# A change to a kernel

A Trainium2 kernel in raw Bass. Each change is traced through the code before it is run; then its result is given, and at the end why.

## The inputs

From the reference program:

~~~python
kernel_name = 'mk_xattn_ffn_d2_seqx_r8_6976c0'
~~~

The reference program's inputs, by name, type and shape:

~~~text
x: float32 [32, 128, 128]
ctx_1024: float32 [32, 120, 128]
mask_Bx1xSxS2_ik0: int32 [32, 1, 128, 120]
L0_xattn_Wq: float32 [128, 128]
L0_xattn_Wk: float32 [128, 128]
L0_xattn_Wv: float32 [128, 128]
L0_xattn_gru_wih: float32 [384, 128]
L0_xattn_gru_whh: float32 [384, 128]
L0_xattn_gru_bih: float32 [384]
L0_xattn_gru_bhh: float32 [384]
L0_xattn_slot_norm_w: float32 [128]
L0_xattn_input_norm_w: float32 [128]
L0_ffn_W_router: float32 [8, 128]
L0_ffn_b_router: float32 [8]
L0_ffn_experts_inter: float32 [8, 128, 512]
L0_ffn_experts_out: float32 [8, 512, 128]
L1_xattn_W_Q: float32 [128, 128]
L1_xattn_W_K: float32 [128, 128]
L1_xattn_W_V: float32 [128, 128]
L1_xattn_W_O: float32 [128, 128]
L1_ffn_Wr: float32 [128, 8]
L1_ffn_br: float32 [8]
L1_ffn_W1: float32 [8, 128, 512]
L1_ffn_b1: float32 [8, 512]
L1_ffn_W2: float32 [8, 512, 128]
L1_ffn_b2: float32 [8, 128]
~~~

## The kernel

This version passes the check below. Parts that the changes do not touch are left out, as marked.

~~~python
from contextlib import ExitStack
import concourse.bass as bass
from concourse import mybir
F32 = mybir.dt.float32
BF16 = mybir.dt.bfloat16
I32 = mybir.dt.int32
ALU = mybir.AluOpType
ACT = mybir.ActivationFunctionType
AX = mybir.AxisListType.X
B, S, D = 32, 128, 128
M = 120
G = 4
SLOTS = 2
NG = B // G // SLOTS
ITERS = 3
E, HID = 8, 512
HC = HID // 128
# ... lines 18 to 23 stand in the diff
BIG = 1.0e30
EPS_LN, EPS_RMS = 1e-5, 1e-6
STOP = 9
def build(nc, t, out):
    ctx = ExitStack()
    with ctx:
        def sb(name, shape, dt=F32, of=ctx):
            return of.enter_context(nc.sbuf_tensor(name, shape, dt))
        def sem(name):
# ... lines 33 to 39 stand in the diff
        ident = sb("ident", [128, 128])
        ident_bf = sb("ident_bf", [128, 128], BF16)
        ones_bf = sb("ones_bf", [128, 128], BF16)
# ... lines 43 to 49 stand in the diff
        raw = sb("raw", [128, 11, D])
        wqk = sb("wqk", [128, 2, D])
# ... lines 52 to 65 left out
        hs = sb("hs", [128, B, D])
        ye = sb("ye", [128, E * CT, D])
        yg = [sb(f"yg{s}", [128, 2, D]) for s in range(SLOTS)]
        pick = [sb(f"pick{s}", [128, 2], I32) for s in range(SLOTS)]
        lg = sb("lg", [128, B, E])
        gate = sb("gate", [128, 2, B])
        slot_i = sb("slot_i", [128, 2, B], I32)
        def per(name, shape, dt=F32, of=ctx):
            return [sb(f"{name}{s}", shape, dt, of) for s in range(SLOTS)]
        gt = sb("gt", [128, B, E])
        ge = sb("ge", [128, B, E])
        gw = sb("gw", [128, B, E])
        gm = [sb(f"gm{k}", [128, E, B]) for k in range(2)]
        gmb = sb("gmb", [128, E, B], BF16)
# ... lines 80 to 85 left out
        base = [sb(f"base{l}", [128, E, B]) for l in range(2)]
        base_i = sb("base_i", [128, E, B], I32)
        sl = [sb(f"sl{k}", [128, B]) for k in range(2)]
        xe = per("xe", [128, CT, D])
        xeT = per("xeT", [128, CAP0])
# ... lines 91 to 97 stand in the diff
        cT = per("cT", [128, G, M], of=early)
        g_s = per("g_s", [128, G, M], of=early)
        v_s = per("v_s", [M, G, D + 1], of=early)
        vr_s = per("vr_s", [M, G, D + 1], of=early)
        st = per("st", [128, G * 6], of=early)
# ... lines 103 to 116 left out
        ex = per("ex", [M, G, S], of=early)
        upT = per("upT", [128, G * S], of=early)
        tr = per("tr", [128, G * S], of=early)
        tz = per("tz", [128, G * S], of=early)
        qn = per("qn", [128, G * S], of=early)
# ... lines 122 to 154 stand in the diff
        setup_ev = sem("setup_ev")
        setup_m = sem("setup_m")
        setup_done = sem("setup_done")
        zeroed = sem("zeroed")
        stored = sem("stored")
        F = {k: sem(f"f_{k}") for k in
             ("d dd ex pos posr tot slot scat w0 w1 in0 in1 T Tev h hevD hevA y yevD yevA out").split()}
        route_steps = [0]
# ... lines 163 to 183 stand in the diff
        NWD = 19
        def occ(i, it, s, per_turn=ITERS):
            return i * (per_turn * SLOTS) + it * SLOTS + s + 1
        def occ1(i, s):
            return i * SLOTS + s + 1
# ... lines 189 to 206 stand in the diff
            for k, name in enumerate(("L0_xattn_Wv", "L1_xattn_W_Q", "L1_xattn_W_K", "L1_xattn_W_V", "L1_xattn_W_O")):
                at = (W_V, W_QQ, W_KK, W_VV, W_OO)[k]
# ... lines 209 to 227 left out
            with sp.Fori(1, NG) as i:
                for s in range(SLOTS):
                    sp.wait_ge(A["f_lgev"], occ1(i - 1, s))
# ... lines 231 to 265 stand in the diff
            def step(i, s):
                b, v, turn = batch_of(i, s, 3)
                if inside(b) and (not isinstance(b, int) or b >= SLOTS):
                    sp.wait_ge(C["T"], b - 1)
                    sp.wait_ge(C["mb"], b - 1)
# ... lines 271 to 277 stand in the diff
            sp.wait_ge(stored, 16 * (B // G))
        @block.gpsimd
        def _(pool):
            pool.memset(ident[:, :], 0.0).then_inc(k_pool, 1)
            pool.memset(ones_bf[:, :], 1.0).then_inc(k_pool, 1)
            pool.memset(minus_half[:, :], -0.5).then_inc(k_pool, 1)
            pool.memset(eps_ln[:, :], EPS_LN).then_inc(k_pool, 1)
            pool.memset(eps_rms[:, :], EPS_RMS).then_inc(k_pool, 1)
            pool.memset(ones_row[:, :], 1.0).then_inc(k_pool, 1)
            for s in range(SLOTS):
                pool.memset(v_s[s][:, :, D:D + 1], 1.0).then_inc(k_pool, 1)
            pool.wait_ge(k_pool, 8)
            pool.affine_select(out=ident[:, :], in_=ident[:, :], compare_op=ALU.not_equal, fill=1.0,
                               base=0, pattern=[[-1, 128]], channel_multiplier=1).then_inc(k_pool, 1)
            pool.affine_select(out=before[:, :], in_=ones_bf[:, :], compare_op=ALU.is_gt, fill=0.0,
                               base=0, pattern=[[1, 128]], channel_multiplier=-1).then_inc(k_pool, 1)
            pool.iota(base_i[:, :, :], pattern=[[CAP0, E], [0, B]], base=0, channel_multiplier=0).then_inc(k_pool, 1)
# ... lines 295 to 301 stand in the diff
            pool.wait_ge(k_pool, 15)
            pool.memset(chain[:, :, 0:1], 0.0).then_inc(k_pool, 1)
            for e in range(E):
                pool.memset(eight[:, :, e:e + 1], float(E - e)).then_inc(k_pool, 1)
            for s in range(SLOTS):
# ... lines 307 to 312 stand in the diff
                pool.wait_ge(A[s_src], n)
                pool.tensor_tensor(mid[0:rows, :], src, eps[0:rows, :], ALU.add).then_inc(A[s_mid], 1)
                pool.wait_ge(A[s_mid], n)
                pool.tensor_tensor(dst[0:rows, :], mid[0:rows, :], minus_half[0:rows, :], ALU.pow).then_inc(A[s_dst], 1)
            with pool.Fori(0, NG) as i:
# ... lines 318 to 323 left out
                for it in range(ITERS):
# ... lines 325 to 327 left out
                    for s in range(SLOTS):
# ... lines 329 to 331 left out
                        pool.tensor_scalar(tz[s][:, :], tz[s][:, :], 0.5, 0.5, ALU.mult, ALU.add).then_inc(A["i_z2"], 1)
# ... lines 333 to 336 left out
                        pool.tensor_tensor(uu[s][:, :], uu[s][:, :], tz[s][:, :], ALU.mult).then_inc(A["i_v"], 1)
                        pool.wait_ge(A["i_v"], n)
                        pool.wait_ge(A["i_z"], n)
                        pool.tensor_tensor(sT[s][:, :], uu[s][:, :], nn[s][:, :], ALU.add).then_inc(A["i_s"], 1)
# ... lines 341 to 343 left out
                for s in range(SLOTS):
                    n = occ1(i, s)
                    pool.wait_ge(A["f_x"], n)
# ... lines 347 to 372 stand in the diff
                pool.wait_ge(C[s_src], n)
                pool.tensor_tensor(mid[:, :], src[:, 1:2], eps_ln[:, 0:1], ALU.add).then_inc(C[s_mid], 1)
                pool.wait_ge(C[s_mid], n)
                pool.tensor_tensor(dst[:, :], mid[:, :], minus_half[:, 0:1], ALU.pow).then_inc(C[s_dst], 1)
            def step(i, s):
                b, v, turn = batch_of(i, s, -3)
                if inside(b):
                    pool.wait_ge(C["ln2"], b + 1)
                    pool.tensor_copy(hs[:, bass.ds(b, 1), :], hb[v][:, :].unsqueeze(1)).then_inc(C["keep"], 1)
                b, v, turn = batch_of(i, s, 3)
                if inside(b):
                    pool.to_reg(b)
# ... lines 385 to 409 stand in the diff
            act.wait_ge(setup_T, 1)
            for j in range(4):
                act.activation(wT[:, j, :], bank[0][:, j * D:(j + 1) * D], ACT.Identity,
# ... lines 413 to 420 left out
            act.activation(mT[:, :], bank[3][:, 128:256], ACT.Identity, scale=win[:, 0:1]).then_inc(setup_ev, 1)
            with act.Fori(0, NG) as i:
# ... lines 423 to 436 left out
                for it in range(ITERS):
# ... lines 438 to 456 left out
                    for s in range(SLOTS):
                        n = occ(i, it, s)
                        act.wait_ge(A["i_uT"], n)
                        act.activation(upT[s][:, :], bank[4 * s + 2][:, :], ACT.Identity).then_inc(A["i_uTev"], 1)
# ... lines 461 to 469 left out
                        act.activation(nn[s][:, :], qn[s][:, :], ACT.Tanh, bias=gbi[:, 2:3]).then_inc(A["i_n"], 1)
                for s in range(SLOTS):
# ... lines 472 to 487 stand in the diff
                            act.activation(hT[s][:, c, CAP0 // 2:CAP0], bank[3 + 2 * (c % 2)][:, 0:CAP0 // 2],
                                           ACT.Relu, **bias).then_inc(f["hevA"], 1)
# ... lines 490 to 495 stand in the diff
                if inside(b):
                    act.wait_ge(C["nm"], b * 4 + g + 1)
                    for j in range(HG):
                        h = HG * g + j
                        last = act.activation(pr[v][:, h, :], bank[g][:, j * M:(j + 1) * M], ACT.Exp, bias=nm[v][:, h:h + 1],
                                              accum_out=den[v][:, h:h + 1])
                    last.then_inc(C["ex"], 1)
            def keep_pT(i, s, g):
                b, v, turn = batch_of(i, s, -1)
                if inside(b):
                    act.wait_ge(C["pt"], b * 4 + g + 1)
                    act.activation(pT[v][:, g * 512:(g + 1) * 512], bank[4 + g % 2][0:M, :], ACT.Identity).then_inc(C["pev"], 1)
            def step(i, s):
                exponentials(i, s, 0)
                b, v, turn = batch_of(i, s, -2)
                if inside(b):
                    act.wait_ge(C["pv"], b + 1)
                    act.activation(oT[v][:, :], bank[7][:, 0:S], ACT.Identity).then_inc(C["oTev"], 1)
                keep_pT(i, s, 0)
                b, v, turn = batch_of(i, s, -3)
                if inside(b):
                    act.wait_ge(C["T2"], b + 1)
                    act.activation(hbT[v][:, :], bank[6][:, 0:S], ACT.Identity).then_inc(C["T2ev"], 1)
                exponentials(i, s, 1)
                keep_pT(i, s, 1)
                b, v, turn = batch_of(i, s, 1)
                if inside(b):
                    act.wait_ge(C["T"], b + 1)
                    act.activation(caT[v][:, :], bank[6][:, 0:M], ACT.Identity)
                    act.activation(haT[v][:, :], bank[6][:, D:2 * D], ACT.Identity).then_inc(C["Tev"], 1)
                exponentials(i, s, 2)
                keep_pT(i, s, 2)
                b0, v0, turn0 = batch_of(i, s, 0)
                if inside(b) or inside(b0):
                    act.wait_ge(C["kqv"], b + 1)
                if inside(b):
                    act.activation(kT[v][:, :], bank[6][:, 0:M], ACT.Identity)
                    last = act.activation(qT[v][:, :], bank[6][:, D:2 * D], ACT.Identity)
                if inside(b0):
                    last = act.activation(blocks(va[v0]), bank[6][0:M, 2 * D:3 * D].rearrange("p (h d) -> p h d", h=H), ACT.Identity)
                if inside(b) or inside(b0):
                    last.then_inc(C["kqev"], 1)
# ... lines 538 to 544 stand in the diff
            pe.wait_ge(k_pool, K_POOL)
            for j in range(11):
                pe.transpose(bank[j // 4][:, (j % 4) * D:(j % 4 + 1) * D], raw[:, j, :], ident[:, :])
            pe.transpose(bank[3][:, 0:E], small[:, :], ident[0:E, 0:E])
# ... lines 549 to 551 left out
            with pe.Fori(0, NG) as i:
# ... lines 553 to 640 left out
                for s in range(SLOTS):
                    n = occ1(i, s)
                    b0, b1, b2, b3 = bank[4 * s:4 * s + 4]
                    pe.wait_ge(A["f_T2ev"], n)
# ... lines 645 to 673 stand in the diff
                        for r in range(CT):
                            o = bank[6 + r // 4][:, (r % 4) * D:(r % 4 + 1) * D]
                            if l:
                                pe.matmul(o, ones_row[:, :], b2r[:, bass.ds((i * SLOTS + s) * D, D)], start=True, stop=False)
                            for c in range(HC):
# ... lines 679 to 684 stand in the diff
                if inside(b):
                    if g == 0:
                        pe.wait_ge(C["kb"], b + 1)
                        pe.wait_ge(C["mb"], b + 1)
                    if not isinstance(b, int) or b:
                        pe.wait_ge(C["ex"], b * 4 + g - 3)
# ... lines 691 to 694 left out
            def turned(i, s, g):
                b, v, turn = batch_of(i, s, -1)
                if inside(b):
                    pe.wait_ge(C["norm"], b * 4 + g + 1)
                    for h in range(HG):
                        last = pe.transpose(bank[4 + g % 2][0:M, h * S:(h + 1) * S], pr[v][:, HG * g + h, :], ident[:, :])
                    last.then_inc(C["pt"], 1)
            def products(i, s, k, g):
                b, v, turn = batch_of(i, s, k)
# ... lines 704 to 712 left out
            def step(i, s):
# ... lines 714 to 719 left out
                turned(i, s, 0)
                if inside(b3):
# ... lines 722 to 731 stand in the diff
                        pe.wait_ge(C["lgev"], b3 + 1)
                    pe.wait_ge(C[f"in{v1}"], 32 * (turn1 + 1))
                    pe.wait_ge(C["ln"], b1 + 1)
                    pe.transpose(bank[6][:, 0:M], ca[v1][:, :], ident[0:M, 0:M])
                    pe.transpose(bank[6][:, D:2 * D], ha[v1][:, :], ident[:, :]).then_inc(C["T"], 1)
                scores(i, s, 2)
                turned(i, s, 2)
                if inside(b1):
                    pe.wait_ge(C["Tev"], b1 + 1)
# ... lines 741 to 751 left out
                if inside(b2):
                    if inside(b1) or inside(b0):
                        pe.wait_ge(C["kqev"], b1 + 1)
                    elif inside(b3):
                        pe.wait_ge(C["lgev"], b3 + 1)
                    pe.wait_ge(C["oTev"], b2 + 1)
# ... lines 758 to 764 stand in the diff
            dve.tensor_tensor(gb2[:, :], gbi[:, 0:2], gbh[:, 0:2], ALU.add).then_inc(setup_m, 1)
            dve.wait_ge(setup_m, 1)
            dve.tensor_scalar(gb2[:, :], gb2[:, :], 0.5, None, ALU.mult).then_inc(setup_m, 1)
            dve.tensor_scalar(wslot[:, :], wslot[:, :], float(D) ** -0.5, None, ALU.mult).then_inc(setup_m, 1)
            dve.wait_ge(setup_m, 3)
            dve.wait_ge(k_pool, K_POOL)
            dve.tensor_reduce(band[:, :], ident[:, :].rearrange("p (c j d) -> p j c d", j=HG, d=DK), AX.XY, ALU.add).then_inc(setup_m, 1)
            def ln(src, s, n, st_n, mv_n, rr_n, ln_n):
# ... lines 773 to 776 left out
                dve.wait_ge(k_pool, K_POOL)
# ... lines 778 to 871 left out
            def route(l, logits_n):
# ... lines 873 to 875 left out
                def step(ins):
                    steps[0] += 1
                    ins.then_inc(f["dd"], 1)
                    dve.wait_ge(f["dd"], steps[0])
# ... lines 880 to 905 left out
                dve.tensor_copy(gx[:, :], g1[:, :]).then_inc(f["pos"], 1)
                dve.wait_ge(f["posr"], l + 1)
                pos = bank[0][:, 0:E * B].rearrange("p (e b) -> p e b", e=E)
                tot = bank[1][:, 0:E * B].rearrange("p (e b) -> p e b", e=E)
# ... lines 910 to 917 left out
                dve.tensor_scalar(gv[:, :, :], gp[:, :, :], cap, float(2 * ROWS), ALU.is_ge, ALU.mult).then_inc(f["tot"], 1)
                step(dve.tensor_tensor(gp[:, :, :], gp[:, :, :], base[l][:, :, :], ALU.add))
                step(dve.tensor_tensor(gp[:, :, :], gp[:, :, :], gv[:, :, :], ALU.add))
                for k in range(2):
                    step(dve.tensor_tensor(gv[:, :, :], gp[:, :, :], gm[k][:, :, :], ALU.mult))
                    step(dve.tensor_reduce(sl[k][:, :], by_batch(gv), AX.X, ALU.add))
                    step(dve.tensor_tensor(gw[:, :, :], ge[:, :, :], by_batch(gm[k]), ALU.mult))
                    step(dve.tensor_reduce(g1[:, :], gw[:, :, :], AX.X, ALU.add))
# ... lines 926 to 932 stand in the diff
            def experts_dve(l):
                f = F
                with dve.Fori(0, E // SLOTS) as i:
# ... lines 936 to 949 left out
            def scaled(k, b, v, x):
                return dict(in0=yg[v][:, k, :], scalar=gate[:, k, bass.ds(b, 1)], in1=x, op0=ALU.mult, op1=ALU.add)
            def kept(b):
                return xs[:, bass.ds(b, 1), :].rearrange("p a d -> p (a d)")
# ... lines 954 to 961 left out
            def maxima(i, s, g):
                b, v, turn = batch_of(i, s, 0)
# ... lines 964 to 970 left out
                    dve.tensor_scalar(nm[v][:, hd], mxa[v][:, hd], -BIG / 10, -1.0, ALU.max, ALU.mult).then_inc(C["nm"], 1)
            def normalised(i, s, k, g):
                b, v, turn = batch_of(i, s, k)
# ... lines 974 to 977 left out
                    dve.tensor_scalar(dg[v][:, hd], den[v][:, hd], 1.0e-30, None, ALU.max).then_inc(C["den"], 1)
# ... lines 979 to 983 left out
            def step(i, s):
                maxima(i, s, 0)
                b, v, turn = batch_of(i, s, -3)
                if inside(b):
                    dve.wait_ge(C["mv2"], b + 1)
                    dve.wait_ge(C["rr2"], b + 1)
                    dve.tensor_scalar(hb[v][:, :], kept(b), mvb[v][:, 0:1], rsb[v][:, :],
                                      ALU.subtract, ALU.mult).then_inc(C["ln2"], 1)
                normalised(i, s, -1, 3)
                maxima(i, s, 1)
                if inside(b):
                    dve.wait_ge(C["lg"], b + 1)
                    dve.tensor_tensor(lg[:, bass.ds(b, 1), :], bank[6][:, 0:E].unsqueeze(1),
                                      br[1][:, :].unsqueeze(1), ALU.add).then_inc(C["lgev"], 1)
                normalised(i, s, 0, 0)
                b, v, turn = batch_of(i, s, 1)
                if inside(b):
                    dve.wait_ge(C[f"in{v}"], 32 * (turn + 1))
                    dve.tensor_scalar(mb[v][:, :], mk[v][:, :], 0.0, -BIG, ALU.is_equal, ALU.mult).then_inc(C["mb"], 1)
                b2, v2, turn2 = batch_of(i, s, 2)
                if inside(b2):
                    dve.wait_ge(C[f"g{v2}"], 32 * (turn2 + 1))
                    dve.scalar_tensor_tensor(out=kept(b2), **scaled(0, b2, v2, kept(b2))).then_inc(C["x1"], 1)
                    dve.wait_ge(C["x1"], b2 + 1)
                    dve.scalar_tensor_tensor(out=kept(b2), **scaled(1, b2, v2, kept(b2))).then_inc(C["x2"], 1)
                    stats(b2, sta[v2], mva[v2], "x2", "st", "mv")
                maxima(i, s, 2)
                normalised(i, s, 0, 1)
                maxima(i, s, 3)
                if inside(b):
                    dve.wait_ge(C["kqev"], b + 1)
                    dve.tensor_tensor(kb[v][:, :, :], kT[v][:, :].unsqueeze(1).to_broadcast([128, HG, M]),
                                      band[:, :].unsqueeze(2).to_broadcast([128, HG, M]), ALU.mult).then_inc(C["kb"], 1)
                b, v, turn = batch_of(i, s, -2)
                if inside(b):
                    dve.wait_ge(C["w"], b + 1)
                    dve.tensor_tensor(kept(b), bank[6][:, 0:D], kept(b), ALU.add).then_inc(C["x3"], 1)
                    stats(b, stb[v], mvb[v], "x3", "st2", "mv2")
                normalised(i, s, 0, 2)
                if inside(b2):
                    dve.wait_ge(C["mv"], b2 + 1)
                    dve.wait_ge(C["rr"], b2 + 1)
                    dve.tensor_scalar(ha[v2][:, :], kept(b2), mva[v2][:, 0:1], rsa[v2][:, :],
                                      ALU.subtract, ALU.mult).then_inc(C["ln"], 1)
            route(0, B // G)
# ... lines 1029 to 1042 stand in the diff
        'L0_ffn_experts_out', 'L1_xattn_W_Q', 'L1_xattn_W_K', 'L1_xattn_W_V', 'L1_xattn_W_O', 'L1_ffn_Wr',
        'L1_ffn_br', 'L1_ffn_W1', 'L1_ffn_b1', 'L1_ffn_W2', 'L1_ffn_b2']
# ... lines 1045 to 1059 left out
~~~

## The check

Each version is built for the chip and then run in the instruction-level simulator with its race detector on. The run must end, and the outputs must be finite and agree with the reference within bounds. A version can fail by a data race, a semaphore race, a deadlock, NaN or inf, wrong values, a read of memory that it has not written, or a refusal by the build. The simulator fills memory that was never written with NaN and refuses most reads of bytes that still belong to an earlier tile. The race detector takes semaphore waits and drains, with what follows from them, as order. Queue order serves between TensorE's matmuls and transposes, except in the row-tile case below; on another engine it does not order a compute instruction's write after an earlier compute instruction's read, whatever the distance. It also counts as data races, when nothing orders them, two engines on one PSUM bank and 32-partition quadrant, reads included; two matmuls from different row tiles of one tiling mode into one bank and quadrant; and two Pool instructions in which different Q7 cores both read or both write the same 16 partitions, the cores being counted from each operand's start partition. A wait on an engine's compute instruction covers its earlier compute instructions. Most reads of SBUF or PSUM bytes last written under another tensor's name are refused, padding included.

## Change 1, to the kernel above

~~~diff
--- before.py
+++ after.py
@@ -18,6 +18,8 @@
 CAP0 = 640
 CAP1 = 20
 ROWS = E * CAP0
+ROWS1 = E * CAP1
+HR = ROWS1 // 2
 CT = CAP0 // 128
 H, DK = 16, 8
 HG = 4
@@ -33,7 +35,7 @@
             return ctx.enter_context(nc.semaphore(name))
         def sems(names):
             return {n: sem("s_" + n) for n in names.split()}
-        rows_d = [nc.dram_tensor(f"rows{l}", [ROWS, D], F32, kind="Internal").ap() for l in range(2)]
+        rows_d = nc.dram_tensor("rows", [ROWS, D], F32, kind="Internal").ap()
         res_d = [nc.dram_tensor(f"res{l}", [ROWS, D], F32, kind="Internal").ap() for l in range(2)]
         bank = [ctx.enter_context(nc.psum_tensor(f"bank{i}", [128, 512], F32)) for i in range(8)]
         bank4 = None
@@ -43,7 +45,7 @@
         before = sb("before", [128, 128], BF16)
         ones_row = sb("ones_row", [1, 128])
         band = sb("band", [128, HG])
-        iota_e = sb("iota_e", [128, E])
+        iota_row = sb("iota_row", [128, ROWS1])
         minus_half = sb("minus_half", [128, G])
         eps_ln = sb("eps_ln", [128, G])
         eps_rms = sb("eps_rms", [128, G])
@@ -91,7 +93,8 @@
         w1 = per("w1", [128, HID])
         w2 = per("w2", [128, HC, D])
         hT = per("hT", [128, HC, CAP0])
-        va = per("va", [M, H, D])
+        zone = ExitStack()
+        va = per("va", [M, H, D], of=zone)
         early = ExitStack()
         x_s = per("x_s", [128, G, D], of=early)
         c_s = per("c_s", [M, G, D], of=early)
@@ -122,33 +125,43 @@
         nn = per("nn", [128, G * S], of=early)
         uu = per("uu", [128, G * S], of=early)
         early.close()
-        ca = per("ca", [M, D])
-        mk = per("mk", [128, M], I32)
-        mb = per("mb", [128, M], BF16)
-        caT = per("caT", [128, M])
-        kT = per("kT", [128, M])
-        kb = per("kb", [128, HG, M])
-        sta = per("sta", [128, 6])
-        mva = per("mva", [128, 2])
-        pwa = per("pwa", [128, 1])
-        rsa = per("rsa", [128, 1])
-        ha = per("ha", [128, D])
-        haT = per("haT", [128, S])
-        qT = per("qT", [128, S])
-        mxa = per("mxa", [128, H])
-        nm = per("nm", [128, H])
-        pr = per("pr", [128, H, M])
-        pT = per("pT", [M, H * S])
-        den = per("den", [128, H])
-        dg = per("dg", [128, H])
-        rden = per("rden", [128, H])
-        oT = per("oT", [128, S])
-        stb = per("stb", [128, 6])
-        mvb = per("mvb", [128, 2])
-        pwb = per("pwb", [128, 1])
-        rsb = per("rsb", [128, 1])
-        hb = per("hb", [128, D])
-        hbT = per("hbT", [128, S])
+        mid = ExitStack()
+        ca = per("ca", [M, D], of=mid)
+        mk = per("mk", [128, M], I32, of=mid)
+        mb = per("mb", [128, M], BF16, of=mid)
+        caT = per("caT", [128, M], of=mid)
+        kT = per("kT", [128, M], of=mid)
+        kb = per("kb", [128, HG, M], of=mid)
+        sta = per("sta", [128, 6], of=mid)
+        mva = per("mva", [128, 2], of=mid)
+        pwa = per("pwa", [128, 1], of=mid)
+        rsa = per("rsa", [128, 1], of=mid)
+        ha = per("ha", [128, D], of=mid)
+        haT = per("haT", [128, S], of=mid)
+        qT = per("qT", [128, S], of=mid)
+        mxa = per("mxa", [128, H], of=mid)
+        nm = per("nm", [128, H], of=mid)
+        pr = per("pr", [128, H, M], of=mid)
+        pT = per("pT", [M, H * S], of=mid)
+        den = per("den", [128, H], of=mid)
+        dg = per("dg", [128, H], of=mid)
+        rden = per("rden", [128, H], of=mid)
+        oT = per("oT", [128, S], of=mid)
+        stb = per("stb", [128, 6], of=mid)
+        mvb = per("mvb", [128, 2], of=mid)
+        pwb = per("pwb", [128, 1], of=mid)
+        rsb = per("rsb", [128, 1], of=mid)
+        hb = per("hb", [128, D], of=mid)
+        hbT = per("hbT", [128, S], of=mid)
+        mid.close()
+        zone.close()
+        xe1T = sb("xe1T", [128, E, B, CAP1])
+        yb = sb("yb", [HR, 2, B, D])
+        hg = per("hg", [128, G, D])
+        sel = per("sel", [128, G, ROWS1])
+        cm = per("cm", [128, ROWS1])
+        cn = per("cn", [128, ROWS1])
+        cmT = per("cmT", [HR, 2, S])
         w_in = sem("w_in")
         k_pool = sem("k_pool")
         setup_T = sem("setup_T")
@@ -163,21 +176,23 @@
         C = {k: sem("c_" + k) for k in
              ("in0 in1 g0 g1 pick x1 x2 st mv pw rr ln T Tev kqv kqev kb mb s mx nm ex den rd norm pt pev pv "
               "oTev w x3 st2 mv2 pw2 rr2 ln2 keep T2 T2ev lg lgev").split()}
+        L = sems("sel0 sel hg disp dev st yb cm cn c ct ctev y")
         Z = {k: sem("z_" + k) for k in "a b".split()}
         A = sems("ctx_in0 x_in0 ctx_in1 x_in1 ctx_ms ctx_rr ctx_T ctx_Tev ctx_G ctx_Gev ctx_V ctx_Vev "
                  "x_st x_mv x_rr x_ln x_T x_Tev "
                  "i_tok i_ms i_pw i_rr i_sn i_snT i_snTev i_sc i_mx i_nb i_ex i_rm i_vr i_u i_cs i_ci i_ut "
                  "i_uT i_uTev i_hn i_r i_z i_xn i_tr i_tz i_r2 i_q i_q2 i_n i_z2 i_d i_v i_s "
                  "f_T f_x f_st f_mv f_pw f_rr f_ln f_T2 f_T2ev f_lg f_lgev f_keep x_pw ctx_pw")
-        K_POOL = 29
+        K_POOL = 31
         block = ctx.enter_context(nc.Block())
         W_V, W_IH, W_HH, W_QQ, W_KK, W_VV, W_OO = 0, 1, 4, 7, 8, 9, 10
         x_v = t["x"].rearrange("(g b) s d -> g s b d", b=G)
         c_v = t["ctx_1024"].rearrange("(g b) m d -> g m b d", b=G)
         out_v = out.rearrange("b s d -> s b d")
-        base_v = [r.rearrange("(p r) d -> p (r d)", p=128) for r in rows_d]
+        base_v = rows_d.rearrange("(p r) d -> p (r d)", p=128)
         res_v = [r.rearrange("(e c p) d -> e p c d", e=E, p=128) for r in res_d]
-        rows_v = [r.rearrange("(e c p) d -> e p c d", e=E, p=128) for r in rows_d]
+        rows_v = rows_d.rearrange("(e c p) d -> e p c d", e=E, p=128)
+        back_v = res_d[1].rearrange("(e b r) d -> e r b d", e=E, r=CAP1)
         w1_v = (t["L0_ffn_experts_inter"], t["L1_ffn_W1"])
         w2_v = [w.rearrange("e (c p) d -> e p c d", p=128) for w in (t["L0_ffn_experts_out"], t["L1_ffn_W2"])]
         mask_v = t["mask_Bx1xSxS2_ik0"].rearrange("b a s m -> (b a) s m")
@@ -189,18 +204,17 @@
         def blocks(a):
             w = a[:, :, :].rearrange("p h d -> p (h d)")
             return bass.AP(tensor=w.tensor, offset=w.offset, ap=[list(w.ap[0]), [D + DK, H], [1, DK]])
-        FIRST, LAST = -3, B + 2
         def batch_of(i, s, k):
             return i * SLOTS + s + k, (s + k) % SLOTS, i + (s + k) // SLOTS
         def inside(b):
             return not isinstance(b, int) or 0 <= b < B
-        def pipeline(eng, step):
-            for b in range(FIRST, 2 * SLOTS):
+        def pipeline(eng, step, first=-3, low=2 * SLOTS, high=B - 2 * SLOTS, last=B + 2):
+            for b in range(first, low):
                 step(b // SLOTS, b % SLOTS)
-            with eng.Fori(2, (B - 3) // SLOTS) as i:
+            with eng.Fori(low // SLOTS, high // SLOTS) as i:
                 for s in range(SLOTS):
                     step(i, s)
-            for b in range((B - 3) // SLOTS * SLOTS, LAST + 1):
+            for b in range(high, last + 1):
                 step(b // SLOTS, b % SLOTS)
         @block.sync
         def _(sp):
@@ -231,35 +245,32 @@
                     sp.wait_ge(A["f_keep"], occ1(i - 1, s))
                     sp.dma_start(c_s[s][:, :, :], c_v[bass.ds(i * SLOTS + s, 1)].rearrange("a m b d -> m (a b) d")).then_inc(A[f"ctx_in{s}"], 16)
                     sp.dma_start(x_s[s][:, :, :], x_v[bass.ds(i * SLOTS + s, 1)].rearrange("a m b d -> m (a b) d")).then_inc(A[f"x_in{s}"], 16)
-            def experts_sp(l):
-                f = F
-                def weights(i, s):
-                    sp.dma_start(w1[s][:, :], w1_v[l][bass.ds(i * SLOTS + s, 1)].rearrange("a p n -> p (a n)")).then_inc(f[f"w{s}"], 16)
-                    sp.dma_start(w2[s][:, :, :], w2_v[l][bass.ds(i * SLOTS + s, 1)].rearrange("a p c d -> p (a c) d")).then_inc(f[f"w{s}"], 16)
-                def rows(i, s):
-                    sp.dma_start(xe[s][:, :, :], rows_v[l][bass.ds(i * SLOTS + s, 1)].rearrange("a p c d -> p (a c) d")).then_inc(f[f"in{s}"], 16)
-                def store(i, s):
-                    sp.wait_ge(f["yevA"], occ1(i, s) + l * E)
-                    sp.wait_ge(f["yevD"], occ1(i, s) + l * E)
-                    sp.dma_start(res_v[l][bass.ds(i * SLOTS + s, 1)].rearrange("a p c d -> p (a c) d"),
-                                 ye[:, bass.ds((i * SLOTS + s) * CT, CT), :]).then_inc(f["out"], 16)
-                for s in range(SLOTS):
-                    weights(0, s)
-                sp.wait_ge(f["scat"], 16 * 2 * B * (l + 1))
-                for s in range(SLOTS):
-                    rows(0, s)
-                with sp.Fori(1, E // SLOTS) as i:
-                    for s in range(SLOTS):
-                        store(i - 1, s)
-                        weights(i, s)
-                        rows(i, s)
-                for s in range(SLOTS):
-                    store(E // SLOTS - 1, s)
+            def weights(l, e, s):
+                e = bass.ds(e, 1)
+                sp.dma_start(w1[s][:, :], w1_v[l][e].rearrange("a p n -> p (a n)")).then_inc(F[f"w{s}"], 16)
+                sp.dma_start(w2[s][:, :, :], w2_v[l][e].rearrange("a p c d -> p (a c) d")).then_inc(F[f"w{s}"], 16)
+            def rows(e, s):
+                sp.dma_start(xe[s][:, :, :], rows_v[bass.ds(e, 1)].rearrange("a p c d -> p (a c) d")).then_inc(F[f"in{s}"], 16)
+            def store(l, e, done):
+                sp.wait_ge(F["yevA"], e + 1 + l * E)
+                sp.wait_ge(F["yevD"], e + 1 + l * E)
+                sp.dma_start(res_v[l][bass.ds(e, 1)].rearrange("a p c d -> p (a c) d"),
+                             ye[:, bass.ds(e * CT, CT), :]).then_inc(done, 16)
             sp.wait_ge(Z["a"], 1)
-            for l in range(2):
-                for j in range(ROWS // 128 // CT):
-                    sp.dma_start(base_v[l][:, j * CT * D:(j + 1) * CT * D], ye[:, 0:CT, :].rearrange("p c d -> p (c d)")).then_inc(zeroed, 16)
-            experts_sp(0)
+            for j in range(ROWS // 128 // CT):
+                sp.dma_start(base_v[:, j * CT * D:(j + 1) * CT * D], ye[:, 0:CT, :].rearrange("p c d -> p (c d)")).then_inc(zeroed, 16)
+            for s in range(SLOTS):
+                weights(0, s, s)
+            sp.wait_ge(F["scat"], 16 * 2 * B)
+            for s in range(SLOTS):
+                rows(s, s)
+            with sp.Fori(1, E // SLOTS) as i:
+                for s in range(SLOTS):
+                    store(0, (i - 1) * SLOTS + s, F["out"])
+                    weights(0, i * SLOTS + s, s)
+                    rows(i * SLOTS + s, s)
+            for s in range(SLOTS):
+                store(0, E - SLOTS + s, F["out"])
             for s in range(SLOTS):
                 sp.dma_start(ca[s][:, :], t["ctx_1024"][s]).then_inc(C[f"in{s}"], 16)
                 sp.dma_start(mk[s][:, :], mask_v[s]).then_inc(C[f"in{s}"], 16)
@@ -271,7 +282,15 @@
                     sp.dma_start(ca[v][:, :], t["ctx_1024"][bass.ds(b, 1)].rearrange("a m d -> m (a d)")).then_inc(C[f"in{v}"], 16)
                     sp.dma_start(mk[v][:, :], mask_v[bass.ds(b, 1)].rearrange("a q m -> q (a m)")).then_inc(C[f"in{v}"], 16)
             pipeline(sp, step)
-            experts_sp(1)
+            for s in range(SLOTS):
+                weights(1, s, s)
+            for e in range(E):
+                store(1, e, L["st"])
+                if e + SLOTS < E:
+                    weights(1, e + SLOTS, e % SLOTS)
+                sp.wait_ge(L["st"], 16 * (e + 1))
+                p = e % 4 * CAP1
+                sp.dma_start(yb[p:p + CAP1, e // 4, :, :], back_v[e]).then_inc(L["yb"], 16)
             with sp.Fori(0, B // G) as i:
                 sp.wait_ge(Z["b"], (i + 1) * G)
                 sp.dma_start(out_v[:, bass.ds(i * G, G), :], xs[:, bass.ds(i * G, G), :]).then_inc(stored, 16)
@@ -295,7 +314,7 @@
             pool.wait_ge(k_pool, 11)
             pool.tensor_copy(base[0][:, :, :], base_i[:, :, :]).then_inc(k_pool, 1)
             pool.wait_ge(k_pool, 12)
-            pool.iota(base_i[:, :, :], pattern=[[CAP0, E], [CAP1, B]], base=0, channel_multiplier=0).then_inc(k_pool, 1)
+            pool.iota(base_i[:, :, :], pattern=[[CAP1, E], [0, B]], base=0, channel_multiplier=0).then_inc(k_pool, 1)
             pool.wait_ge(k_pool, 13)
             pool.tensor_copy(base[1][:, :, :], base_i[:, :, :]).then_inc(k_pool, 1)
             pool.memset(chain[:, :, :], 1.0).then_inc(k_pool, 1)
@@ -307,6 +326,11 @@
                 pool.memset(va[s][:, :, :], 0.0).then_inc(k_pool, 1)
             for s in range(SLOTS):
                 pool.memset(yg[s][:, :, :], 0.0).then_inc(k_pool, 1)
+            pool.wait_ge(k_pool, 28)
+            row_i = base_i[:, 0:ROWS1 // B, :].rearrange("p e b -> p (e b)")
+            pool.iota(row_i, pattern=[[1, ROWS1]], base=0, channel_multiplier=0).then_inc(k_pool, 1)
+            pool.wait_ge(k_pool, 29)
+            pool.tensor_copy(iota_row[:, :], row_i).then_inc(k_pool, 1)
             pool.memset(ye[:, :, :], 0.0).then_inc(Z["a"], 1)
             pool.tensor_copy(ident_bf[:, :], ident[:, :]).then_inc(k_pool, 1)
             def power(src, dst, rows, n, s_src, s_mid, mid, s_dst, eps):
@@ -347,26 +371,22 @@
                     pool.tensor_copy(xs[:, bass.ds((i * SLOTS + s) * G, G), :], x_s[s][:, :, :])
                     pool.wait_ge(A["f_ln"], n)
                     pool.tensor_copy(hs[:, bass.ds((i * SLOTS + s) * G, G), :], tok[s][:, :, :]).then_inc(A["f_keep"], 1)
-            def dispatch(l):
-                f = F
-                pool.wait_ge(f["slot"], l + 1)
-                if l:
-                    pool.wait_ge(C["keep"], B)
-                else:
-                    pool.wait_ge(A["f_keep"], B // G)
-                pool.wait_ge(zeroed, 16 * 2 * (ROWS // 128 // CT))
+            def dispatch():
+                pool.wait_ge(F["slot"], 1)
+                pool.wait_ge(A["f_keep"], B // G)
+                pool.wait_ge(zeroed, 16 * (ROWS // 128 // CT))
                 for b in range(B):
                     for k in range(2):
-                        pool.indirect_dma_start(out=rows_d[l], out_offset=bass.IndirectOffsetOnAxis(ap=slot_i[:, k, b:b + 1], axis=0),
+                        pool.indirect_dma_start(out=rows_d, out_offset=bass.IndirectOffsetOnAxis(ap=slot_i[:, k, b:b + 1], axis=0),
                                                 in_=hs[:, b, :], in_offset=None, bounds_check=ROWS - 1,
-                                                oob_is_err=False).then_inc(f["scat"], 16)
-            def fetch(l, b, v):
+                                                oob_is_err=False).then_inc(F["scat"], 16)
+            def fetch(b, v):
                 pool.tensor_copy(pick[v][:, :].unsqueeze(2), slot_i[:, :, bass.ds(b, 1)]).then_inc(C["pick"], 1)
-                pool.to_reg(l * B + b + 1)
+                pool.to_reg(b + 1)
                 pool.wait_ge(k_pool, K_POOL)
-                pool.wait_ge(C["pick"], l * B + b + 1)
+                pool.wait_ge(C["pick"], b + 1)
                 for k in range(2):
-                    pool.indirect_dma_start(out=yg[v][:, k, :], out_offset=None, in_=res_d[l],
+                    pool.indirect_dma_start(out=yg[v][:, k, :], out_offset=None, in_=res_d[0],
                                             in_offset=bass.IndirectOffsetOnAxis(ap=pick[v][:, k:k + 1], axis=0),
                                             bounds_check=ROWS - 1, oob_is_err=False).then_inc(C[f"g{v}"], 16)
             def power1(n, src, mid, dst, s_src, s_mid, s_dst):
@@ -385,25 +405,16 @@
                     if not isinstance(b, int) or b >= SLOTS:
                         pool.wait_ge(C["x2"], b - 1)
                         pool.wait_ge(C[f"g{v}"], 32 * turn)
-                    fetch(0, b, v)
+                    fetch(b, v)
                 b, v, turn = batch_of(i, s, 2)
                 if inside(b):
                     power1(b + 1, mva[v], pwa[v], rsa[v], "mv", "pw", "rr")
                 b, v, turn = batch_of(i, s, -2)
                 if inside(b):
                     power1(b + 1, mvb[v], pwb[v], rsb[v], "mv2", "pw2", "rr2")
-            dispatch(0)
+            dispatch()
             pool.wait_ge(F["out"], 16 * E)
             pipeline(pool, step)
-            dispatch(1)
-            pool.wait_ge(F["out"], 16 * E * 2)
-            for s in range(SLOTS):
-                fetch(1, s, s)
-            with pool.Fori(1, B // SLOTS) as i:
-                for s in range(SLOTS):
-                    pool.wait_ge(Z["b"], occ1(i - 1, s))
-                    pool.wait_ge(C[f"g{s}"], 32 * (B // SLOTS + i))
-                    fetch(1, i * SLOTS + s, s)
         @block.scalar
         def _(act):
             act.wait_ge(w_in, 16 * NWD)
@@ -472,16 +483,18 @@
                     n = occ1(i, s)
                     act.wait_ge(A["f_T2"], n)
                     act.activation(snT[s][:, :], bank[4 * s + 1][:, :], ACT.Identity).then_inc(A["f_T2ev"], 1)
+            def router_exp(l):
+                act.wait_ge(F["d"], l + 1)
+                act.activation(ge[:, :, :], gt[:, :, :], ACT.Exp).then_inc(F["ex"], 1)
             def experts_act(l):
                 f = F
-                act.wait_ge(f["d"], l + 1)
-                act.activation(ge[:, :, :], gt[:, :, :], ACT.Exp).then_inc(f["ex"], 1)
                 with act.Fori(0, E // SLOTS) as i:
                     for s in range(SLOTS):
                         n = occ1(i, s) + l * E
-                        act.wait_ge(f["T"], n)
-                        act.activation(xeT[s][:, 0:512], bank[0][:, :], ACT.Identity)
-                        act.activation(xeT[s][:, 512:CAP0], bank[1][:, 0:D], ACT.Identity).then_inc(f["Tev"], 1)
+                        if l == 0:
+                            act.wait_ge(f["T"], n)
+                            act.activation(xeT[s][:, 0:512], bank[0][:, :], ACT.Identity)
+                            act.activation(xeT[s][:, 512:CAP0], bank[1][:, 0:D], ACT.Identity).then_inc(f["Tev"], 1)
                         for c in range(HC):
                             act.wait_ge(f["h"], n * HC - (HC - 1 - c))
                             bias = {"bias": b1T[:, bass.ds((i * SLOTS + s) * HC + c, 1)]} if l else {}
@@ -490,6 +503,7 @@
                         act.wait_ge(f["y"], n)
                         act.activation(ye[:, bass.ds((i * SLOTS + s) * CT, HC), :],
                                        bank[6][:, :].rearrange("p (c d) -> p c d", c=HC), ACT.Identity).then_inc(f["yevA"], 1)
+            router_exp(0)
             experts_act(0)
             def exponentials(i, s, g):
                 b, v, turn = batch_of(i, s, 0)
@@ -538,7 +552,28 @@
                 exponentials(i, s, 3)
                 keep_pT(i, s, 3)
             pipeline(act, step)
+            router_exp(1)
+            def rows_act(i, s):
+                n = occ1(i, s)
+                g = i * SLOTS + s
+                act.activation(hg[s][:, :, :], hs[:, bass.ds(g * G, G), :], ACT.Identity).then_inc(L["hg"], 1)
+                act.wait_ge(L["disp"], n)
+                for j in range(2):
+                    last = act.activation(xe1T[:, :, bass.ds(g * G + 2 * j, 2), :].rearrange("p e b r -> p b e r"),
+                                          bank[2 + 2 * s + j][:, 0:2 * ROWS1].rearrange("p (b e r) -> p b e r", b=2, e=E), ACT.Identity)
+                last.then_inc(L["dev"], 1)
+            act.wait_ge(C["keep"], B)
+            with act.Fori(0, NG) as i:
+                for s in range(SLOTS):
+                    rows_act(i, s)
             experts_act(1)
+            def step(i, s):
+                b, v, turn = batch_of(i, s, 1)
+                if inside(b):
+                    act.wait_ge(L["ct"], b + 1)
+                    act.activation(cmT[v][:, :, :], bank[v][0:HR, 0:2 * S].rearrange("p (k t) -> p k t", k=2),
+                                   ACT.Identity).then_inc(L["ctev"], 1)
+            pipeline(act, step, -1, SLOTS, B - SLOTS, B - 1)
         @block.tensor
         def _(pe):
             pe.wait_ge(w_in, 16 * NWD)
@@ -645,29 +680,34 @@
                     for b in range(G):
                         last = pe.matmul(b2[:, b * E:(b + 1) * E], snT[s][:, b * S:(b + 1) * S], wr[0][:, :], start=True, stop=True)
                     last.then_inc(A["f_lg"], 1)
+            def ranks(l):
+                pe.wait_ge(F["pos"], l + 1)
+                pe.matmul(bank[0][:, 0:E * B], before[:, :], gmb[:, :, :].rearrange("p e b -> p (e b)"), start=True, stop=True)
+                pe.matmul(bank[1][:, 0:E * B], ones_bf[:, :], gmb[:, :, :].rearrange("p e b -> p (e b)"), start=True,
+                          stop=True).then_inc(F["posr"], 1)
             def experts_pe(l):
                 f = F
-                pe.wait_ge(f["pos"], l + 1)
-                pe.matmul(bank[0][:, 0:E * B], before[:, :], gmb[:, :, :].rearrange("p e b -> p (e b)"), start=True, stop=True)
-                pe.matmul(bank[1][:, 0:E * B], ones_bf[:, :], gmb[:, :, :].rearrange("p e b -> p (e b)"), start=True,
-                          stop=True).then_inc(f["posr"], 1)
-                pe.wait_ge(f["tot"], l + 1)
                 with pe.Fori(0, E // SLOTS) as i:
                     for s in range(SLOTS):
                         n = occ1(i, s) + l * E
-                        pe.wait_ge(f[f"in{s}"], 16 * (i + 1) + l * (16 * E // SLOTS))
-                        for c in range(CT):
-                            last = pe.transpose(bank[c // 4][:, (c % 4) * D:(c % 4 + 1) * D], xe[s][:, c, :], ident[:, :])
-                        last.then_inc(f["T"], 1)
-                        pe.wait_ge(f["Tev"], n)
+                        if l == 0:
+                            pe.wait_ge(f[f"in{s}"], 16 * (i + 1))
+                            for c in range(CT):
+                                last = pe.transpose(bank[c // 4][:, (c % 4) * D:(c % 4 + 1) * D], xe[s][:, c, :], ident[:, :])
+                            last.then_inc(f["T"], 1)
+                            pe.wait_ge(f["Tev"], n)
                         pe.wait_ge(f[f"w{s}"], 32 * (i + 1) + l * (32 * E // SLOTS))
                         for c in range(HC):
                             if c >= 2:
                                 pe.wait_ge(f["hevD"], n * HC - (HC - 1 - (c - 2)))
                                 pe.wait_ge(f["hevA"], n * HC - (HC - 1 - (c - 2)))
                             for j in range(2):
+                                if l:
+                                    x = xe1T[:, bass.ds(i * SLOTS + s, 1), j * (B // 2):(j + 1) * (B // 2), :].rearrange("p a b r -> p (a b r)")
+                                else:
+                                    x = xeT[s][:, j * (CAP0 // 2):(j + 1) * (CAP0 // 2)]
                                 last = pe.matmul(bank[2 + 2 * (c % 2) + j][:, 0:CAP0 // 2], w1[s][:, c * 128:(c + 1) * 128],
-                                                 xeT[s][:, j * (CAP0 // 2):(j + 1) * (CAP0 // 2)], start=True, stop=True)
+                                                 x, start=True, stop=True)
                             last.then_inc(f["h"], 1)
                         pe.wait_ge(f["hevD"], n * HC)
                         pe.wait_ge(f["hevA"], n * HC)
@@ -679,6 +719,8 @@
                                 last = pe.matmul(o, hT[s][:, c, r * 128:(r + 1) * 128], w2[s][:, c, :],
                                                  start=(c == 0 and not l), stop=(c == HC - 1))
                         last.then_inc(f["y"], 1)
+            ranks(0)
+            pe.wait_ge(F["tot"], 1)
             experts_pe(0)
             def scores(i, s, g):
                 b, v, turn = batch_of(i, s, 0)
@@ -722,10 +764,10 @@
                     pe.wait_ge(C["ln2"], b3 + 1)
                     pe.transpose(bank[6][:, 0:S], hb[v3][:, :], ident[:, :]).then_inc(C["T2"], 1)
                 scores(i, s, 1)
+                turned(i, s, 1)
                 if inside(b3):
                     pe.wait_ge(C["T2ev"], b3 + 1)
                     pe.matmul(bank[6][:, 0:E], hbT[v3][:, :], wr[1][:, :], start=True, stop=True).then_inc(C["lg"], 1)
-                turned(i, s, 1)
                 products(i, s, -1, 0)
                 if inside(b1):
                     if inside(b3):
@@ -758,7 +800,45 @@
                     pe.matmul(bank[6][:, 0:D], oT[v2][:, :], wT[:, W_OO, :], start=True, stop=True).then_inc(C["w"], 1)
                 products(i, s, -1, 2)
             pipeline(pe, step)
+            ranks(1)
+            def rows_pe(i, s, first=False):
+                n = occ1(i, s)
+                pe.wait_ge(L["sel"], n)
+                pe.wait_ge(L["hg"], n)
+                if not first:
+                    pe.wait_ge(L["dev"], n - SLOTS)
+                for j in range(G):
+                    last = pe.matmul(bank[2 + 2 * s + j // 2][:, j % 2 * ROWS1:(j % 2 + 1) * ROWS1], hg[s][:, j, :], sel[s][:, j, :],
+                                     start=True, stop=True)
+                last.then_inc(L["disp"], 1)
+            for s in range(SLOTS):
+                rows_pe(0, s, True)
+            with pe.Fori(1, NG) as i:
+                for s in range(SLOTS):
+                    rows_pe(i, s)
+            pe.wait_ge(L["dev"], NG * SLOTS)
             experts_pe(1)
+            def step(i, s):
+                b, v, turn = batch_of(i, s, 1)
+                if inside(b):
+                    if isinstance(b, int) and b == 0:
+                        pe.wait_ge(F["yevD"], 2 * E)
+                    pe.wait_ge(L["c"], b + 1)
+                    for k in range(2):
+                        last = pe.transpose(bank[v][0:HR, k * S:(k + 1) * S], cm[v][:, k * HR:(k + 1) * HR], ident[:, :])
+                    last.then_inc(L["ct"], 1)
+                b, v, turn = batch_of(i, s, 0)
+                if inside(b):
+                    if isinstance(b, int) and b == 0:
+                        pe.wait_ge(L["yb"], 16 * E)
+                    if not isinstance(b, int) or b >= SLOTS:
+                        pe.wait_ge(Z["b"], b - 1)
+                    pe.wait_ge(L["ctev"], b + 1)
+                    for k in range(2):
+                        last = pe.matmul(bank[2 + v][:, 0:D], cmT[v][:, k, :], yb[:, k, bass.ds(b, 1), :].rearrange("p a d -> p (a d)"),
+                                         start=(k == 0), stop=(k == 1))
+                    last.then_inc(L["y"], 1)
+            pipeline(pe, step, -1, SLOTS, B - SLOTS, B - 1)
         @block.vector
         def _(dve):
             dve.wait_ge(w_in, 16 * NWD)
@@ -926,7 +1006,8 @@
                     if l == 0:
                         step(dve.tensor_scalar(gx[:, :], g1[:, :], 0.0, float(2 * ROWS), ALU.is_le, ALU.mult))
                         step(dve.tensor_tensor(sl[k][:, :], sl[k][:, :], gx[:, :], ALU.add))
-                    step(dve.tensor_copy(slot_i[:, k, :], sl[k][:, :]))
+                    if l == 0:
+                        step(dve.tensor_copy(slot_i[:, k, :], sl[k][:, :]))
                     step(dve.scalar_tensor_tensor(out=gate[:, k, :], in0=sl[k][:, :], scalar=float(ROWS), in1=g1[:, :],
                                                   op0=ALU.is_lt, op1=ALU.mult))
                 dve.tensor_copy(g1[:, :], gx[:, :]).then_inc(f["slot"], 1)
@@ -1029,14 +1110,40 @@
             experts_dve(0)
             pipeline(dve, step)
             route(1, B)
+            def rows_dve(i, s, first=False):
+                n = occ1(i, s)
+                if not first:
+                    dve.wait_ge(L["disp"], n - SLOTS)
+                for j in range(G):
+                    col = bass.ds((i * SLOTS + s) * G + j, 1)
+                    last = dve.tensor_scalar(sel[s][:, j, :], iota_row[:, :], sl[0][:, col], None, ALU.is_equal)
+                last.then_inc(L["sel0"], 1)
+                dve.wait_ge(L["sel0"], n)
+                for j in range(G):
+                    col = bass.ds((i * SLOTS + s) * G + j, 1)
+                    last = dve.scalar_tensor_tensor(out=sel[s][:, j, :], in0=iota_row[:, :], scalar=sl[1][:, col],
+                                                    in1=sel[s][:, j, :], op0=ALU.is_equal, op1=ALU.add)
+                last.then_inc(L["sel"], 1)
+            for s in range(SLOTS):
+                rows_dve(0, s, True)
+            with dve.Fori(1, NG) as i:
+                for s in range(SLOTS):
+                    rows_dve(i, s)
             experts_dve(1)
-            with dve.Fori(0, B // SLOTS) as i:
-                for s in range(SLOTS):
-                    b = i * SLOTS + s
-                    dve.wait_ge(C[f"g{s}"], 32 * (B // SLOTS + i + 1))
-                    dve.scalar_tensor_tensor(out=kept(b), **scaled(0, b, s, kept(b))).then_inc(C["x1"], 1)
-                    dve.wait_ge(C["x1"], B + b + 1)
-                    dve.scalar_tensor_tensor(out=kept(b), **scaled(1, b, s, kept(b))).then_inc(Z["b"], 1)
+            def step(i, s):
+                b, v, turn = batch_of(i, s, 2)
+                if inside(b):
+                    col = bass.ds(b, 1)
+                    dve.tensor_scalar(cm[v][:, :], iota_row[:, :], sl[0][:, col], gate[:, 0, col], ALU.is_equal, ALU.mult).then_inc(L["cm"], 1)
+                    dve.tensor_scalar(cn[v][:, :], iota_row[:, :], sl[1][:, col], gate[:, 1, col], ALU.is_equal, ALU.mult).then_inc(L["cn"], 1)
+                    dve.wait_ge(L["cm"], b + 1)
+                    dve.wait_ge(L["cn"], b + 1)
+                    dve.tensor_tensor(cm[v][:, :], cm[v][:, :], cn[v][:, :], ALU.add).then_inc(L["c"], 1)
+                b, v, turn = batch_of(i, s, 0)
+                if inside(b):
+                    dve.wait_ge(L["y"], b + 1)
+                    dve.tensor_tensor(kept(b), bank[2 + v][:, 0:D], kept(b), ALU.add).then_inc(Z["b"], 1)
+            pipeline(dve, step, -2, SLOTS, B - SLOTS, B - 1)
 _INS = ['x', 'ctx_1024', 'mask_Bx1xSxS2_ik0', 'L0_xattn_Wq', 'L0_xattn_Wk', 'L0_xattn_Wv', 'L0_xattn_gru_wih',
         'L0_xattn_gru_whh', 'L0_xattn_gru_bih', 'L0_xattn_gru_bhh', 'L0_xattn_slot_norm_w',
         'L0_xattn_input_norm_w', 'L0_ffn_W_router', 'L0_ffn_b_router', 'L0_ffn_experts_inter',
~~~

### Trace

1. The hunks, in order.
- Constants: `ROWS1` = 160, `HR` = 80.
- `rows_d` becomes one DRAM tensor; `iota_e` becomes `iota_row` [128,160].
- `va` moves into `zone`, the attention tiles into `mid`. Both close, and `xe1T`, `yb`, `hg`, `sel`, `cm`, `cn`, `cmT` take their bytes.
- New semaphores `L`; `K_POOL` goes from 29 to 31; new view `back_v`; `pipeline` gets bounds.
- SP: `zeroed` halved; layer 1 stores count on `L["st"]` and reload into `yb`.
- Pool: new `base[1]` pattern, iota into `base_i`, copy to `iota_row`; `dispatch(1)` and the layer-1 fetches are removed.
- ACT: `router_exp`, `rows_act` (`hg`, `xe1T`, banks 2-5), the `cmT` step (banks 0-1).
- PE: `ranks`, `rows_pe`, `xe1T` as operand, `turned(i, s, 1)` moved, a combine step (banks 0-3).
- DVE: `slot_i` only for layer 0, `rows_dve`, the `cm`/`cn` step.

2. The `k_pool` count. Six memsets and two `v_s` memsets give 8. The two selects and the iota give 11, the copy 12, the iota 13, the copy 14, and the two `chain` memsets 16. Eight `eight` memsets give 24, `va` 26, `yg` 28, and `ident_bf` 29, which matches the old constant. The new iota makes 29, the `iota_row` copy 30 and `ident_bf` 31. `wait_ge(k_pool, 28)` orders the iota after the `base[1]` copy's read of `base_i`, and `wait_ge(k_pool, 29)` orders the `iota_row` copy after the iota. `row_i` is 5 × 32 = 160 elements. The counts agree.

3. `pipeline` defaults. low = 4 and high = 28, so `Fori(2, 14)` and the tail runs 28..34. The old form gave (29 // 2) = 14 and 28..34, which is identical. For the combine on PE and ACT the prologue is -1..1, the loop 2..29 and the tail 30..31; the lookahead b+1 ≤ 30 inside the loop. On DVE b+2 ≤ 31. All batches stay in range.

4. SP, layer 0. `zeroed` gets 8 DMAs, 128 in total, and Pool waits 16 × 8. `store(0, e)` waits for `e + 1`, which equals the old `occ1`. `F["out"]` reaches 128 as Pool expects.

5. The removed `dispatch(1)` took with it the waits on `F["slot"]` ≥ 2, `C["keep"]` ≥ B and, through `F["scat"]`, SP's gate on rows. SP's `weights(1, s, s)` stood before the `scat` wait in the old code too, and SP has already waited `yevA` ≥ 8, so `w1`/`w2` are free. `C["keep"]` ≥ B reappears on ACT before `rows_act`.

6. Do the aliased tiles overwrite live attention data? `xe1T` is first written after `L["disp"]`, which follows `L["sel"]`, which follows `route(1)` and `F["posr"]`. `hg` is written after `router_exp(1)`'s `F["d"]` ≥ 2 and `C["keep"]` ≥ 32. `keep` ≥ 32 follows `ln2`, `x3`, `w` and `oTev` of batch 31. The last reads of `hb` and `hbT` precede `lg` of batch 31, which DVE waits on before routing. The point at which `d` is raised lies in lines left out. `yb` is written after `yevA` ≥ 9, later still.

7. SP, layer 1. One `L["st"]` store is in flight at a time, since `wait_ge(L["st"], 16 * (e + 1))` precedes the next. `back_v` has b = 5120/(8·20) = 32, and row e·640 + b·20 + r matches the `(b r)` order of `xe1T[:, e]`. Partitions p = 0, 20, 40, 60 are DMA destinations. Column e·20 + r of `cm` falls in half e // 4 at partition (e % 4)·20 + r, matching `yb`. `L["yb"]` is awaited only at its full 128.

8. `sel[s]`. `rows_dve` waits `disp` ≥ n-2 before overwriting, which covers PE's read at trip n-2. `sel0` orders the second pass after the first. A dropped token has `sl` ≥ 2·`ROWS` and matches no column. In the `scalar_tensor_tensor` all SBUF inputs start at partition 0.

9. `hg[s]`: is the ACT write ordered after PE's read of the same slot? At trip n, ACT writes `hg[s]` first; its last wait is `disp` ≥ n-1 from the previous trip. PE read `hg[s]` at trip n-2 and raised `disp` to n-2. With n = 3: ACT waited `disp` ≥ 2 in trip 2, and PE's read of slot 0 was trip 1. A wait on PE's instruction covers its earlier ones, so the write is ordered.

10. Banks 2-5 in `rows_pe`. Slot 0 uses banks 2 and 3, slot 1 uses 4 and 5, columns 0..319. PE waits `dev` ≥ n-2 before rewriting. The first trips follow `ranks(1)`'s `F["pos"]` ≥ 2 and `L["sel"]`. ACT's last reads of banks 4 and 5 (`keep_pT`) precede its `hg` write, and PE waits `L["hg"]`. Each matmul is `start=True, stop=True` on its own columns, so a clear of the bank's bits costs nothing. `pe.wait_ge(L["dev"], 8)` guards both `xe1T` and the reuse of the banks by `experts_pe(1)`.

11. `experts_pe(1)` without the `T`/`Tev` handshake. In the old code `Tev` ≥ n told PE that ACT had passed `yevA` of expert n-1. Now the down-projection into bank 6 for expert n waits `hevA` ≥ 4n. That ACT instruction comes after ACT's bank-6 copy for n-1, so it covers it. For bank 7, `hevD` ≥ 4n covers DVE likewise if the order in `experts_dve` is the same; those lines are left out. Up-projection c = 0, 1 follows PE's own waits on `hevD`/`hevA` ≥ 4(n-1). ACT's `hT[s]` writes follow its wait `y` ≥ n-1. The dropped wait on `F["tot"]` ≥ 2 guarded bank 0, which is next written after `L["c"]`, raised later on DVE.

12. The moved `turned(i, s, 1)` writes bank 5. It now precedes the wait on `T2ev`. `T2ev` for b3 is raised by ACT after `keep_pT(i, s, 0)` and the previous step's `keep_pT(3)`, which read bank 5. Is that read still ordered? `scores(i, s, 1)` runs just before and waits `ex` ≥ 4b - 2, which is exponentials(1) of the previous step, earlier than its `keep_pT(3)`. `norm` ≥ 4(b-1) + 2 comes from `normalised(0, 1)` of the previous step, whose exponential is also earlier. `ln2` for b3 follows DVE's `normalised(0, 2)`, so at most exponentials(2). The previous PE step waits `kqev` and `oTev`, both before `keep_pT(3)`. It ends with `products(i, s, -1, 2)`, which needs only the g = 2 copy. The g = 3 product of that batch must wait for `keep_pT(3)`; its place lies in lines 714-719 or 741-751, left out. `C["pv"]` for batch offset -2 is awaited by ACT before `keep_pT(0)` and `T2ev`, which PE needs in this same step. So that final product is issued before the `T2ev` wait, and only the left-out head of the step, before `turned(0)`, can hold it. It therefore precedes the moved line, and its read of `pT` comes after the copy out of bank 5.

13. The combine step. Is `cm[v]` for batch b rewritten while PE still transposes b-2? DVE step b-2 writes it, having waited `y` ≥ b-2 in step b-3 (batch b-3). PE's step b-3 transposes batch b-2 before its matmul, so `y` covers it. First case: `cm[0]` for batch 2 is written at DVE step 0, before any `y` wait; steps -2 and -1 have batches -2 and -1 outside, so no wait. PE transposes batch 0 at step -1, after `yevD` ≥ 16 and `c` ≥ 1. DVE then runs step -1 (batch 1) and step 0 (batch 2) with waits only on its own `cm`/`cn`. No wait on `L["ct"]` exists on DVE. The write `dve.tensor_scalar(cm[v]...)` for batch 2 is unordered with PE's read of `cm[0]` for batch 0.

14. The general case holds: batch 3 is written at step 1, after `y` ≥ 1 from PE step 0, which follows the transpose of batch 1. `cmT` and banks 0-3 are covered by `ct`, `ctev` and `Z["b"]` ≥ b-1.

15. Weighing. Nothing earlier fails on the printed lines, with some reliance on omitted routing code. The missing order on `cm[0]` between batch 0's transpose and batch 2's write exists on every schedule. The detector is expected to report a data race there.

Verdict before the run: it fails with a data race (chance of passing: 3 in 100).

### Result

The version failed with a data race.

~~~text
RaceCondition: Single-core race (core 0)
WRITE(sel1) without proper synchronization with prior op READ(hb1) which is Pool instruction #565, but this WRITE is only synchronized with Pool instructions through #564.
Prior Instruction I-1046 :  PL TensorCopy wait:S[c_ln2]>=32 out=[dt.float32@hs_set+3968:[[4096, 128], [1, 128]]] in=[dt.float32@hb1_set:[[128, 128], [1, 128]]]  update:S[c_keep]++1
Current Instruction I-4883 : DVE TensorScalarPtr out=[dt.float32@sel1_set+480:[[640, 128], [1, 160]]] in=[dt.float32@iota_row_set:[[160, 128], [1, 160]], dt.float32@sl0_set+7:[[32, 128], [1, 1]]] op0=AluOpType.is_equal reverse0=False op1=AluOpType.bypass reverse1=False apply_transpose=False is_tensor_scalar_addr=False is_scalar_tensor_tensor=False is_tensor_tensor_scan=False negate_second_output=False  update:S[s_sel0]++1
~~~

## Trying a fix

The prior access is Pool's `hs` copy for batch 31: I-1046, instruction #565, waits `c_ln2` >= 32, reads `hb1` and raises `c_keep`. The current one is DVE I-4883: `sel1_set+480` with `sl0_set+7` is `rows_dve(0, 1, True)` at `j` = 3. Closing `mid` put `sel` over `hb`. DVE's last ordering, `lg` of batch 31, covers PE's transpose of `hb[1]`, not Pool's parallel copy; Pool is covered only through #564. `C["keep"]` >= `B` is awaited on ACT alone, and the first `rows_dve` trips wait for nothing from ACT. DVE needs that wait before writing `sel`; after `route(1, B)` it serves both slots. The same kind of slip is printed in the combine step: `cm[0]` for batch 2 has no wait on PE's transpose of batch 0. It needs `L["ct"]` >= b - 1.

~~~diff
--- before.py
+++ after.py
@@ -1111,4 +1111,5 @@
             pipeline(dve, step)
             route(1, B)
+            dve.wait_ge(C["keep"], B)
             def rows_dve(i, s, first=False):
                 n = occ1(i, s)
@@ -1135,4 +1136,6 @@
                 if inside(b):
                     col = bass.ds(b, 1)
+                    if not isinstance(b, int) or b >= SLOTS:
+                        dve.wait_ge(L["ct"], b - 1)
                     dve.tensor_scalar(cm[v][:, :], iota_row[:, :], sl[0][:, col], gate[:, 0, col], ALU.is_equal, ALU.mult).then_inc(L["cm"], 1)
                     dve.tensor_scalar(cn[v][:, :], iota_row[:, :], sl[1][:, col], gate[:, 1, col], ALU.is_equal, ALU.mult).then_inc(L["cn"], 1)
~~~

`keep` reaches exactly 32 and its last increment needs only `ln2`, so the first wait ends and orders #565 before `sel1`. For batch b the second wait asks for the transpose of batch b - 2, whose `c` DVE has already raised, so no cycle arises; it also orders the rewrite of `cn`. The remaining risk is another reuse of the `mid` bytes or a bank order resting on left-out lines, which the first report may have hidden. Chance of passing: 82 in 100.

The patched version passed the check.

The run confirms that the reported race is gone and that nothing hidden behind it fails; neither wait was tested alone, and the patched version was not run on a chip. Both races are cured. "DVE's last ordering, `lg` of batch 31" is inexact: in `route(1, B)` DVE later awaits `posr` >= 2, which PE raises, and that does not cover Pool's copy either. The `ct` wait adds no order beyond batch 2: from batch 3 on, the wait on `L["y"]` in the step before already covers the transpose. With the `keep` wait, the first selections can no longer overlap Pool's last copy. The `keep` wait could also stand inside `rows_dve` under `first`.

## Why change 1 failed

The rule comes from the message: a write to reused bytes needs a semaphore path from every other engine's last access to them, and a path that stops one Pool instruction short is not enough. Before the change no later tile took these bytes.

The second race follows the same rule between DVE and PE within one tile. The Trainium skill (Trainium Architecture — The Big Picture) says engines synchronize only through semaphores, so on a chip a late Pool copy could put selection values into `hs` for batch 31.

The trace in hindsight. Right outcome, but by another race than the reported one. Step 13 decided it; by the printed code that `cm[0]` race is real, and the patched version closes it with the `L["ct"]` wait, which no run tested alone.

Step 6 is false where it says "The last reads of `hb` and `hbT` precede `lg` of batch 31": Pool's `keep` copy also reads `hb[1]`, and nothing orders it with `lg`. Step 15's "Nothing earlier fails on the printed lines" is false, since the first trip of `rows_dve` on slot 1 races earlier. Step 8 did not look at the `first=True` trips.

Steps 6, 11 and 12 rested on left-out lines. The patched version leaves those places unchanged and passes, which settles them for the simulator only.

To carry over. When closing an `ExitStack` lets new tiles reuse old bytes, take each new tile's first write, including trips whose wait is skipped by a `first` flag, and check that the writing engine itself is ordered after the last read and the last write of the old tiles on every engine. A wait placed on one engine does not cover another engine whose writes start earlier.
